# A change to a kernel

A Trainium2 kernel in Tile. Each change is traced through the code before it is run; then its result is given, and at the end why.

## The kernel

This version passes the check below.

~~~python
from contextlib import ExitStack
import concourse.bass as bass
import concourse.tile as tile
from concourse import mybir
from concourse._compat import with_exitstack
F32 = mybir.dt.float32
F32R = mybir.dt.float32r
I32 = mybir.dt.int32
U32 = mybir.dt.uint32
AF = mybir.ActivationFunctionType
ALU = mybir.AluOpType
AX = mybir.AxisListType
PS = bass.MemoryType.PSUM
DR = bass.MemoryType.DRAM
N, D, L, H, DH = 512, 256, 1601, 16, 16
E, HID = 8, 1024
NLT = 13
CH = [(0, 384), (384, 384), (768, 384), (1152, 449)]
LAG = 2
AHEAD = 3
BLK = 256
EPS = 1e-5
@with_exitstack
def gated_xattn_moe(ctx: ExitStack, tc, x, ctxT, g1, g2, wqT, wkT, wvT, woT, rwT, w1, w2, cmat, crow, out):
    nc = tc.nc
    B = x.shape[0]
    T = B * N
    CAP = T
    NROW = E * CAP + BLK
    NBLK = (2 * T + E * (BLK - 1)) // BLK
    def pe(ins):
        tc.keep_in_program_order(ins)
    xnt = nc.dram_tensor("xn_table", (T + 128, D), F32).ap()
    lst = nc.dram_tensor("slot_list", (NROW, 2), I32).ap()
    const = ctx.enter_context(tc.tile_pool(name="const", bufs=1))
    ident = const.tile([128, 128], F32, name="ident")
    nc.sync.dma_start(out=ident, in_=cmat[0])
    upper = const.tile([128, 128], F32, name="upper")
    nc.sync.dma_start(out=upper, in_=cmat[1])
    ones = const.tile([128, 128], F32, name="ones")
    nc.gpsimd.memset(ones, 1.0)
    rows = const.tile([128, 3, 64], F32, name="rows")
    nc.sync.dma_start(out=rows, in_=crow)
    iota8 = rows[:, 0, 0:E]
    ebase = rows[:, 1, 0:E]
    iotab = rows[:, 2, 0:NBLK]
    pidf = rows[:, 0, 63:64]
    mhalf = const.tile([128, 4], F32, name="mhalf")
    nc.gpsimd.memset(mhalf, -0.5)
    tg = const.tile([128, 2], F32, name="tg")
    nc.sync.dma_start(out=tg[:, 0:1], in_=g1.rearrange("(a b) -> a b", a=1).to_broadcast([128, 1]))
    nc.sync.dma_start(out=tg[:, 1:2], in_=g2.rearrange("(a b) -> a b", a=1).to_broadcast([128, 1]))
    nc.scalar.activation(tg, tg, AF.Tanh)
    cum = const.tile([128, E], F32, name="cum")
    nc.gpsimd.memset(cum, 0.0)
    actx = ExitStack()
    w = actx.enter_context(tc.tile_pool(name="w", bufs=1))
    ws = {}
    for nm, src in (("q", wqT), ("k", wkT), ("v", wvT), ("o", woT)):
        t = w.tile([128, 2, D], F32, name="w" + nm)
        nc.sync.dma_start(out=t, in_=src.rearrange("(k p) f -> p k f", p=128))
        ws[nm] = t
    rw = w.tile([128, 2, E], F32, name="rw")
    nc.sync.dma_start(out=rw, in_=rwT.rearrange("(k p) e -> p k e", p=128))
    li = w.tile([128, NROW // 128, 2], I32, name="li")
    nc.gpsimd.memset(li.rearrange("p a c -> p (a c)"), 0)
    nc.vector.tensor_scalar(li[:, :, 0], li[:, :, 0], pidf, float(T), ALU.add, ALU.add)
    nc.sync.dma_start(out=lst.rearrange("(a p) c -> p a c", p=128), in_=li)
    z = w.tile([128, D], F32, name="z")
    nc.gpsimd.memset(z, 0.0)
    nc.sync.dma_start(out=xnt[T:T + 128, :], in_=z)
    nc.sync.dma_start(out=out[T:T + 128, :], in_=z)
    NQ = 4
    qzs = []
    for i in range(NQ):
        t = w.tile([128, 4, N], F32R, name=f"qz{i}")
        nc.vector.memset(t.rearrange("p a n -> p (a n)").bitcast(F32), 0.0)
        qzs.append(t)
    vxs = []
    for i in range(2):
        t = w.tile([128, NLT, H, DH + 1], F32, name=f"vx{i}")
        nc.gpsimd.memset(t[:, :, :, DH], 1.0)
        vxs.append(t)
    NV = LAG + 2
    vps = []
    for i in range(NV):
        t = w.tile([128, 4, 32], F32, name=f"vp{i}")
        nc.gpsimd.memset(t.rearrange("p a n -> p (a n)"), 0.0)
        vps.append(t)
    dpool = actx.enter_context(tc.tile_pool(name="dscr", bufs=2, space=DR))
    cpool = actx.enter_context(tc.tile_pool(name="ctx", bufs=3))
    kstp = actx.enter_context(tc.tile_pool(name="kst", bufs=3))
    ktp = actx.enter_context(tc.tile_pool(name="kt", bufs=4))
    xp = actx.enter_context(tc.tile_pool(name="xp", bufs=1))
    sm = actx.enter_context(tc.tile_pool(name="sm", bufs=4))
    ep = actx.enter_context(tc.tile_pool(name="ep", bufs=LAG + 1))
    sps = actx.enter_context(tc.tile_pool(name="sps", bufs=3, space=PS))
    avp = actx.enter_context(tc.tile_pool(name="avp", bufs=1, space=PS))
    mps = actx.enter_context(tc.tile_pool(name="mps", bufs=1, space=PS))
    KT, QZ, XT = {}, {}, {}
    def misc(name):
        t = mps.tile([128, 512], F32, name=name, tag="misc")
        return t
    def layernorm(src, dst, nm):
        st = sm.tile([128, 4, 6], F32, name="st" + nm, tag="st", bufs=2)
        mv = sm.tile([128, 4, 2], F32, name="mv" + nm, tag="mv", bufs=2)
        for t in range(4):
            nc.vector.bn_stats(st[:, t, :], src[:, t, :])
            nc.vector.bn_aggr(mv[:, t, :], st[:, t, :])
        rs = sm.tile([128, 4], F32, name="rs" + nm, tag="rs", bufs=2)
        nm_ = sm.tile([128, 4], F32, name="nm" + nm, tag="nmn", bufs=2)
        nc.gpsimd.tensor_scalar(rs, mv[:, :, 1], EPS, None, ALU.add)
        nc.gpsimd.tensor_tensor(rs, rs, mhalf, ALU.pow)
        nc.gpsimd.tensor_scalar(nm_, mv[:, :, 0], -1.0, None, ALU.mult)
        for t in range(4):
            nc.gpsimd.tensor_scalar(dst[:, t, :], src[:, t, :], nm_[:, t:t + 1], rs[:, t:t + 1], ALU.add, ALU.mult)
    def transposed(src, dst, k, nm):
        ps = misc(nm)
        for t in range(4):
            pe(nc.tensor.transpose(ps[:, 128 * t:128 * t + 128], src[:, t, 128 * k:128 * k + 128], ident))
        nc.vector.tensor_copy(dst[:, k, :], ps)
    def prep(b):
        xt = xp.tile([128, 4, D], F32, name=f"x{b}", tag="x", bufs=2)
        nc.sync.dma_start(out=xt, in_=x[b].rearrange("(t p) d -> p t d", p=128))
        XT[b] = xt
        cts = []
        for c, (o, n) in enumerate(CH):
            ct = cpool.tile([128, 2, 449], F32, name=f"ct{b}_{c}", tag="ct")
            nc.sync.dma_start(out=ct[:, :, 0:n], in_=ctxT[b].rearrange("(k p) l -> p k l", p=128)[:, :, o:o + n])
            cts.append(ct)
            if c == 2:
                break
        xn = xp.tile([128, 4, D], F32, name=f"xn{b}", tag="xn")
        layernorm(xt, xn, f"a{b}")
        yield
        xnT = xp.tile([128, 2, N], F32, name=f"xnT{b}", tag="xnT")
        for k in range(2):
            transposed(xn, xnT, k, f"tp{b}_{k}")
            yield
        qd = dpool.tile([2, D, N], F32, name=f"qd{b}", tag="qd")
        for m in range(2):
            ps = misc(f"qp{b}_{m}")
            for k in range(2):
                pe(nc.tensor.matmul(ps, ws["q"][:, k, 128 * m:128 * m + 128], xnT[:, k, :], start=k == 0, stop=k == 1))
            qs = kstp.tile([128, 2, N], F32R, name=f"qs{b}_{m}", tag="kst")
            nc.scalar.activation(qs[:, 0, :], ps, AF.Copy, scale=-1.0 / 16.0)
            nc.vector.scalar_tensor_tensor(qs[:, 1, :], ps, -1.0 / 16.0, qs[:, 0, :].bitcast(F32), ALU.mult, ALU.subtract)
            nc.sync.dma_start(out=qd[:, 128 * m:128 * m + 128, :].rearrange("a p n -> p a n"), in_=qs.bitcast(F32))
            yield
        kd = dpool.tile([2, D, L], F32, name=f"kd{b}", tag="kd")
        vx = vxs[b % 2]
        for c, (o, n) in enumerate(CH):
            if c == 3:
                ct = cpool.tile([128, 2, 449], F32, name=f"ct{b}_{c}", tag="ct")
                nc.sync.dma_start(out=ct[:, :, 0:n], in_=ctxT[b].rearrange("(k p) l -> p k l", p=128)[:, :, o:o + n])
                cts.append(ct)
            ct = cts[c]
            for m in range(2):
                ps = misc(f"kp{b}_{c}_{m}")
                for k in range(2):
                    pe(nc.tensor.matmul(ps[:, 0:n], ws["k"][:, k, 128 * m:128 * m + 128], ct[:, k, 0:n], start=k == 0, stop=k == 1))
                ks = kstp.tile([128, 2, N], F32R, name=f"ks{b}_{c}_{m}", tag="kst")
                nc.scalar.copy(ks[:, 0, 0:n], ps[:, 0:n])
                nc.vector.tensor_tensor(ks[:, 1, 0:n], ps[:, 0:n], ks[:, 0, 0:n].bitcast(F32), ALU.subtract)
                nc.sync.dma_start(out=kd[:, 128 * m:128 * m + 128, o:o + n].rearrange("a p l -> p a l"), in_=ks[:, :, 0:n].bitcast(F32))
                yield
            lts = list(range(o // 128, o // 128 + 3)) + ([12] if c == 3 else [])
            for g in range(0, len(lts), 2):
                sub = lts[g:g + 2]
                ps = misc(f"vq{b}_{c}_{g}")
                for i, lt in enumerate(sub):
                    r = min(128, L - 128 * lt)
                    lo = 128 * lt - o
                    for k in range(2):
                        pe(nc.tensor.matmul(ps[0:r, 256 * i:256 * i + 256], ct[:, k, lo:lo + r], ws["v"][:, k, :], start=k == 0, stop=k == 1))
                rr = [min(128, L - 128 * lt) for lt in sub]
                if len(set(rr)) == 1:
                    nc.vector.tensor_copy(vx[0:rr[0], sub[0]:sub[0] + len(sub), :, 0:DH],
                                          ps[0:rr[0], 0:256 * len(sub)].rearrange("p (s h d) -> p s h d", s=len(sub), d=DH))
                else:
                    for i, lt in enumerate(sub):
                        nc.vector.tensor_copy(vx[0:rr[i], lt, :, 0:DH], ps[0:rr[i], 256 * i:256 * i + 256].rearrange("p (h d) -> p h d", d=DH))
                yield
        SRC[b] = (kd, qd)
    SRC = {}
    loaded = set()
    s_done = set()
    def load_heads():
        for b in SRC:
            for hg in range(4):
                if (b, hg) in loaded or (b > 0 and (b - 1, hg) not in s_done):
                    continue
                loaded.add((b, hg))
                kd, qd = SRC[b]
                kt = ktp.tile([128, 2, L], F32R, name=f"kt{b}_{hg}", tag="kt")
                qz = qzs[hg]
                for par in range(2):
                    for r in range(4):
                        p0 = 64 * par + 16 * r
                        s = kd[r // 2, 64 * hg:64 * hg + 64, :].rearrange("(p a d) l -> a d p l", p=2, a=2)[par]
                        nc.sync.dma_start(out=kt[p0:p0 + 16, :, :].bitcast(F32), in_=s)
                        s = qd[r % 2, 64 * hg:64 * hg + 64, :].rearrange("(p a d) n -> a d p n", p=2, a=2)[par]
                        nc.sync.dma_start(out=qz[p0:p0 + 16].rearrange("q (p a) n -> q a p n", a=2)[:, par].bitcast(F32), in_=s)
                KT[b, hg] = kt
                QZ[b, hg] = qz
                if b > 0:
                    return
    AN = {}
    def post_hg(b, hg, avs):
        if hg == 0:
            an = xp.tile([128, 4, D], F32, name=f"an{b}", tag="an")
            AN[b] = an
        ps = misc(f"avt{b}_{hg}")
        for t in range(4):
            pe(nc.tensor.transpose(ps[:, 128 * t:128 * t + 128], avs[:, 128 * t:128 * t + 128], ident))
        v = ps.rearrange("p (t j c) -> p t j c", t=4, j=4)
        rd = sm.tile([128, 4, 4], F32, name=f"rd{b}_{hg}", tag="rd", bufs=2)
        nc.vector.reciprocal(rd, v[:, :, :, DH])
        nc.vector.tensor_tensor(AN[b][:, :, 64 * hg:64 * hg + 64].rearrange("p t (j d) -> p t j d", d=DH), v[:, :, :, 0:DH],
                                rd.unsqueeze(3).to_broadcast([128, 4, 4, DH]), ALU.mult)
        yield
        if hg == 3:
            yield from post(b)
    def post(b):
        an, xt = AN[b], XT[b]
        anT = xp.tile([128, 2, N], F32, name=f"anT{b}", tag="xnT2")
        for k in range(2):
            transposed(an, anT, k, f"at{b}_{k}")
            yield
        x1 = xp.tile([128, 4, D], F32, name=f"x1{b}", tag="x1")
        for g in range(2):
            ps = misc(f"op{b}_{g}")
            for i in range(2):
                t = 2 * g + i
                for k in range(2):
                    pe(nc.tensor.matmul(ps[:, 256 * i:256 * i + 256], anT[:, k, 128 * t:128 * t + 128], ws["o"][:, k, :], start=k == 0, stop=k == 1))
            nc.vector.scalar_tensor_tensor(x1[:, 2 * g:2 * g + 2, :].rearrange("p a d -> p (a d)"), ps, tg[:, 0:1],
                                           xt[:, 2 * g:2 * g + 2, :].rearrange("p a d -> p (a d)"), ALU.mult, ALU.add)
            yield
        nc.sync.dma_start(out=out[N * b:N * b + N, :].rearrange("(t p) d -> p t d", p=128), in_=x1)
        xn = xp.tile([128, 4, D], F32, name=f"xm{b}", tag="an")
        layernorm(x1, xn, f"f{b}")
        nc.sync.dma_start(out=xnt[N * b:N * b + N, :].rearrange("(t p) d -> p t d", p=128), in_=xn)
        yield
        xnT = xp.tile([128, 2, N], F32, name=f"xmT{b}", tag="xnT2")
        for k in range(2):
            transposed(xn, xnT, k, f"xt{b}_{k}")
            yield
        ps = misc(f"lg{b}")
        for t in range(4):
            for k in range(2):
                pe(nc.tensor.matmul(ps[:, E * t:E * t + E], xnT[:, k, 128 * t:128 * t + 128], rw[:, k, :], start=k == 0, stop=k == 1))
        lg = sm.tile([128, 4, E], F32, name=f"lgs{b}", tag="lg", bufs=2)
        nc.vector.tensor_copy(lg.rearrange("p t e -> p (t e)"), ps[:, 0:4 * E])
        yield
        mx = sm.tile([128, 4, 8], F32, name=f"mx{b}", tag="mx", bufs=2)
        ix = sm.tile([128, 4, 8], U32, name=f"ix{b}", tag="ix", bufs=2)
        for t in range(4):
            nc.vector.max(mx[:, t, :], lg[:, t, :])
            nc.vector.max_index(ix[:, t, :], mx[:, t, :], lg[:, t, :])
        ixf = sm.tile([128, 2, 4], F32, name=f"ixf{b}", tag="ixf", bufs=2)
        nc.vector.tensor_copy(ixf, ix[:, :, 0:2].rearrange("p t k -> p k t"))
        oh = sm.tile([128, 2, 4, E], F32, name=f"oh{b}", tag="oh", bufs=2)
        for k in range(2):
            nc.vector.tensor_tensor(oh[:, k], iota8.unsqueeze(1).to_broadcast([128, 4, E]),
                                    ixf[:, k, :].unsqueeze(2).to_broadcast([128, 4, E]), ALU.is_equal)
        ms = sm.tile([128, 4, E], F32, name=f"ms{b}", tag="ms", bufs=2)
        nc.gpsimd.tensor_tensor(ms, oh[:, 0], oh[:, 1], ALU.add)
        cs = sm.tile([128, 4, E], F32, name=f"cs{b}", tag="cs", bufs=2)
        for t in range(4):
            nc.gpsimd.tensor_copy(cs[:, t, :], cum)
            nc.gpsimd.tensor_tensor(cum, cum, ms[:, t, :], ALU.add)
        yield
        ps = misc(f"rk{b}")
        for t in range(4):
            pe(nc.tensor.matmul(ps[:, E * t:E * t + E], upper, ms[:, t, :], start=True, stop=False))
            pe(nc.tensor.matmul(ps[:, E * t:E * t + E], ones, cs[:, t, :], start=False, stop=True))
        rk = sm.tile([128, 4, E], F32, name=f"rks{b}", tag="rk", bufs=2)
        nc.vector.tensor_tensor(rk, ps[:, 0:4 * E].rearrange("p (t e) -> p t e", e=E), ebase.unsqueeze(1).to_broadcast([128, 4, E]), ALU.add)
        yield
        for k in range(2):
            nc.gpsimd.tensor_tensor(oh[:, k], oh[:, k], rk, ALU.mult)
        df = sm.tile([128, 2, 4], F32, name=f"df{b}", tag="df", bufs=2)
        nc.vector.tensor_reduce(df, oh, AX.X, ALU.add)
        di = sm.tile([128, 8], I32, name=f"di{b}", tag="di", bufs=2)
        nc.vector.tensor_copy(di, df.rearrange("p k t -> p (k t)"))
        ee = sm.tile([128, 4], F32, name=f"ee{b}", tag="ee", bufs=2)
        nc.gpsimd.tensor_tensor(ee, mx[:, :, 1], mx[:, :, 0], ALU.subtract)
        nc.scalar.activation(ee, ee, AF.Exp)
        wt = sm.tile([128, 2, 4], F32, name=f"wt{b}", tag="wt", bufs=2)
        nc.gpsimd.tensor_scalar(wt[:, 0, :], ee, 1.0, None, ALU.add)
        nc.vector.reciprocal(wt[:, 0, :], wt[:, 0, :])
        nc.gpsimd.tensor_tensor(wt[:, 1, :], ee, wt[:, 0, :], ALU.mult)
        en = sm.tile([128, 8, 2], I32, name=f"en{b}", tag="en", bufs=2)
        nc.gpsimd.tensor_scalar(en[:, :, 1].bitcast(F32), wt.rearrange("p k t -> p (k t)"), tg[:, 1:2], None, ALU.mult)
        for t in range(4):
            nc.gpsimd.tensor_scalar(en[:, t::4, 0], pidf.to_broadcast([128, 2]), float(N * b + 128 * t), None, ALU.add)
        for i in range(8):
            nc.gpsimd.indirect_dma_start(out=lst, out_offset=bass.IndirectOffsetOnAxis(di[:, i:i + 1], 0),
                                         in_=en[:, i, :], in_offset=None, bounds_check=NROW - 1, oob_is_err=False)
            if i % 2:
                yield
    def run_all(g):
        for _ in g:
            pass
    work = []
    def step(n=1):
        for _ in range(n):
            while work:
                try:
                    next(work[0])
                    break
                except StopIteration:
                    work.pop(0)
    run_all(prep(0))
    load_heads()
    its = [(b, hg, lt) for b in range(B) for hg in range(4) for lt in range(NLT)]
    NP = 2 * len(its)
    S, ET = {}, {}
    av = [None]
    def rows_of(lt):
        return min(128, L - 128 * lt)
    def emit_s(p):
        if p >= NP:
            return
        b, hg, lt = its[p // 2]
        pr = p % 2
        r = rows_of(lt)
        s = sps.tile([128, 2, N], F32, name=f"s{p}", tag="s")
        S[p] = s
        for h in range(2):
            pe(nc.tensor.matmul(s[0:r, h, :], KT[b, hg][:, pr, 128 * lt:128 * lt + r], QZ[b, hg][:, 2 * pr + h, :], start=True, stop=True))
        if lt == NLT - 1 and pr == 1:
            s_done.add((b, hg))
    def emit_av(it):
        if it < 0 or it >= len(its):
            return
        b, hg, lt = its[it]
        r = rows_of(lt)
        if lt == 0:
            a = avp.tile([128, N], F32, name=f"av{it}", tag="av")
            av[0] = a
        for j in range(4):
            pe(nc.tensor.matmul(av[0][32 * j:32 * j + 32, :], vps[it % NV][0:r, j, :], ET[it][0:r, j, :], start=lt == 0, stop=lt == NLT - 1))
        del ET[it]
        if lt == NLT - 1:
            avs = sm.tile([128, N], F32, name=f"avs{it}", tag="avs", bufs=2)
            nc.scalar.copy(avs, av[0])
            work.insert(0, post_hg(b, hg, avs))
    for p in range(AHEAD):
        emit_s(p)
    for p in range(NP + 2 * LAG):
        it, pr = p // 2, p % 2
        if p < NP:
            b, hg, lt = its[it]
            r = rows_of(lt)
            if hg == 0 and lt == 0 and pr == 0 and b + 1 < B:
                work.append(prep(b + 1))
            if pr == 0:
                e = ep.tile([128, 4, N], F32, name=f"e{it}", tag="e")
                ET[it] = e
                rc = sm.tile([128, 4], F32, name=f"rc{it}", tag="rc")
            s = S.pop(p)
            nm = sm.tile([128, 2], F32, name=f"nm{p}", tag="nm")
            nc.vector.tensor_reduce(nm[0:r], s[0:r], AX.X, ALU.min)
            for h in range(2):
                j = 2 * pr + h
                nc.scalar.activation(ET[it][0:r, j, :], s[0:r, h, :], AF.Exp, bias=nm[0:r, h:h + 1], scale=-1.0, accum_out=rc[0:r, j:j + 1])
            if pr == 1:
                nc.vector.reciprocal(rc[0:r], rc[0:r])
                nc.gpsimd.tensor_tensor(vps[it % NV][0:r, :, 0:DH + 1], vxs[b % 2][0:r, lt, 4 * hg:4 * hg + 4, :],
                                        rc[0:r].unsqueeze(2).to_broadcast([r, 4, DH + 1]), ALU.mult)
        emit_s(p + AHEAD)
        if pr == 0:
            emit_av(it - LAG)
        else:
            step()
            load_heads()
    while work:
        step()
    actx.close()
    fctx = ExitStack()
    fc = fctx.enter_context(tc.tile_pool(name="fc", bufs=1))
    wp = fctx.enter_context(tc.tile_pool(name="fw", bufs=2))
    fp = fctx.enter_context(tc.tile_pool(name="fp", bufs=2))
    tps = fctx.enter_context(tc.tile_pool(name="tps", bufs=2, space=PS))
    hps = fctx.enter_context(tc.tile_pool(name="hps", bufs=3, space=PS))
    yps = fctx.enter_context(tc.tile_pool(name="yps", bufs=2, space=PS))
    ps = tps.tile([128, 512], F32, name="cnt", tag="t")
    pe(nc.tensor.matmul(ps[:, 0:E], ones, cum, start=True, stop=True))
    ci = fc.tile([128, E], I32, name="ci")
    nc.vector.tensor_scalar(ci, ps[:, 0:E], float(BLK - 1), None, ALU.add)
    nc.vector.tensor_scalar(ci, ci, 8, None, ALU.arith_shift_right)
    nb = fc.tile([128, E], F32, name="nb")
    nc.vector.tensor_copy(nb, ci)
    cb = fc.tile([128, E], F32, name="cb")
    nc.vector.tensor_copy(cb[:, 0:1], nb[:, 0:1])
    for e in range(1, E):
        nc.vector.tensor_tensor(cb[:, e:e + 1], cb[:, e - 1:e], nb[:, e:e + 1], ALU.add)
    be = fc.tile([128, NBLK], F32, name="be")
    bs = fc.tile([128, NBLK], F32, name="bs")
    tmp = fc.tile([128, NBLK], F32, name="tmp")
    nc.vector.memset(be, 0.0)
    nc.vector.memset(bs, 0.0)
    for e in range(E):
        nc.vector.tensor_scalar(tmp, iotab, cb[:, e:e + 1], None, ALU.is_ge)
        nc.vector.tensor_tensor(be, be, tmp, ALU.add)
        nc.vector.scalar_tensor_tensor(bs, tmp, nb[:, e:e + 1], bs, ALU.mult, ALU.add)
    nc.vector.tensor_tensor(bs, iotab, bs, ALU.subtract)
    nc.vector.tensor_scalar(bs, bs, float(BLK), None, ALU.mult)
    nc.vector.scalar_tensor_tensor(bs, be, float(CAP), bs, ALU.mult, ALU.add)
    bi = fc.tile([128, 2, NBLK], I32, name="bi")
    nc.vector.tensor_scalar(bi[:, 0, :], bs, float(E * CAP), None, ALU.min)
    nc.vector.tensor_scalar(bi[:, 1, :], be, float(E - 1), None, ALU.min)
    st = {}
    sp_last = [None]
    def pin_sp(n0):
        for ins in list(nc.cur_bb.bb.instructions)[n0:]:
            if ins.engine == mybir.EngineType.SP:
                if sp_last[0] is not None:
                    tc.add_manual_dep(ins, sp_last[0], mybir.DependencyInfo(mybir.DependencyClass.NoSync, mybir.DependencyReason.DATA), reason="order")
                sp_last[0] = ins.name
    def load(i):
        n0 = len(nc.cur_bb.bb.instructions)
        row = nc.sync.value_load(bi[0:1, 0, i:i + 1], min_val=0, max_val=E * CAP)
        ex = nc.sync.value_load(bi[0:1, 1, i:i + 1], min_val=0, max_val=E - 1)
        ids = fp.tile([128, 2, 2], I32, name=f"ids{i}", tag="ids", bufs=4)
        nc.sync.dma_start(out=ids, in_=lst[bass.DynSlice(row, BLK), :].rearrange("(s p) c -> p s c", p=128))
        wa = wp.tile([128, 2, HID], F32, name=f"wa{i}", tag="wa")
        nc.sync.dma_start(out=wa, in_=w1[bass.DynSlice(ex, 1), :, :].rearrange("o (k p) h -> p (o k) h", p=128))
        wb = wp.tile([128, 8, D], F32, name=f"wb{i}", tag="wb")
        nc.sync.dma_start(out=wb, in_=w2[bass.DynSlice(ex, 1), :, :].rearrange("o (k p) h -> p (o k) h", p=128))
        pin_sp(n0)
        xr = fp.tile([128, 2, D], F32, name=f"xr{i}", tag="xr")
        for s in range(2):
            nc.gpsimd.indirect_dma_start(out=xr[:, s, :], out_offset=None, in_=xnt, in_offset=bass.IndirectOffsetOnAxis(ids[:, s, 0:1], 0),
                                         bounds_check=T + 127, oob_is_err=False)
        was = wp.tile([128, 2, 2, HID], F32R, name=f"was{i}", tag="was")
        wbs = wp.tile([128, 2, 8, D], F32R, name=f"wbs{i}", tag="wbs")
        for src, dst in ((wa.rearrange("p k h -> p (k h)"), was.rearrange("p a k h -> p a (k h)")),
                         (wb.rearrange("p k h -> p (k h)"), wbs.rearrange("p a k h -> p a (k h)"))):
            nc.scalar.copy(dst[:, 0, :], src)
            nc.gpsimd.tensor_tensor(dst[:, 1, :], src, dst[:, 0, :].bitcast(F32), ALU.subtract)
        st[i] = (ids, xr, was, wbs)
    def xpose(i):
        ids, xr, was, wbs = st[i]
        ps = tps.tile([128, 512], F32, name=f"xps{i}", tag="t")
        for k in range(2):
            for s in range(2):
                pe(nc.tensor.transpose(ps[:, 256 * k + 128 * s:256 * k + 128 * s + 128], xr[:, s, 128 * k:128 * k + 128], ident))
        xs = fp.tile([128, 2, 2, BLK], F32R, name=f"xs{i}", tag="xs")
        nc.vector.tensor_copy(xs[:, 0].rearrange("p k n -> p (k n)"), ps)
        nc.vector.tensor_tensor(xs[:, 1].rearrange("p k n -> p (k n)"), ps, xs[:, 0].rearrange("p k n -> p (k n)").bitcast(F32), ALU.subtract)
        st[i] = (ids, xs, was, wbs)
    def gemm1(i):
        ids, xs, was, wbs = st[i]
        hs = fp.tile([128, 2, 8, BLK], F32R, name=f"hs{i}", tag="hs")
        for g in range(4):
            ps = hps.tile([128, 2, BLK], F32, name=f"hp{i}_{g}", tag="h")
            for u in range(2):
                m = 2 * g + u
                n = 0
                for k in range(2):
                    for a, c in ((0, 0), (0, 1), (1, 0)):
                        pe(nc.tensor.matmul(ps[:, u, :], was[:, a, k, 128 * m:128 * m + 128], xs[:, c, k, :], start=n == 0, stop=n == 5))
                        n += 1
            gl = fp.tile([128, 2, BLK], F32, name=f"gl{i}_{g}", tag="gl", bufs=3)
            nc.scalar.activation(gl, ps, AF.Gelu)
            nc.vector.tensor_copy(hs[:, 0, 2 * g:2 * g + 2, :], gl)
            nc.vector.tensor_tensor(hs[:, 1, 2 * g:2 * g + 2, :], gl, hs[:, 0, 2 * g:2 * g + 2, :].bitcast(F32), ALU.subtract)
        st[i] = (ids, hs, wbs)
    def gemm2(i):
        ids, hs, wbs = st.pop(i)
        ps = yps.tile([128, 2, D], F32, name=f"yp{i}", tag="y")
        ys = fp.tile([128, 2, D], F32, name=f"ys{i}", tag="ys")
        for s in range(2):
            n = 0
            for k in range(8):
                for a, c in ((0, 0), (0, 1), (1, 0)):
                    pe(nc.tensor.matmul(ps[:, s, :], hs[:, a, k, 128 * s:128 * s + 128], wbs[:, c, k, :], start=n == 0, stop=n == 23))
                    n += 1
            nc.vector.tensor_scalar(ys[:, s, :], ps[:, s, :], ids[:, s, 1:2].bitcast(F32), None, ALU.mult)
            nc.gpsimd.indirect_dma_start(out=out, out_offset=bass.IndirectOffsetOnAxis(ids[:, s, 0:1], 0), in_=ys[:, s, :], in_offset=None,
                                         bounds_check=T + 127, oob_is_err=True, compute_op=ALU.add)
    load(0)
    xpose(0)
    load(1)
    gemm1(0)
    for i in range(NBLK):
        if i + 1 < NBLK:
            xpose(i + 1)
            gemm1(i + 1)
        gemm2(i)
        if i + 2 < NBLK:
            load(i + 2)
    fctx.close()
_INS = ["x", "ctx_1024", "g_xattn", "g_ffn", "L0_xattn_Wq", "L0_xattn_Wk", "L0_xattn_Wv", "L0_xattn_Wo", "L0_ffn_router_w", "L0_ffn_w1", "L0_ffn_w2"]
def _layout(inputs):
    import numpy as np
    c = np.ascontiguousarray
    B = inputs["x"].shape[0]
    a = {
        "x": c(inputs["x"]),
        "ctxT": c(np.transpose(inputs["ctx_1024"], (0, 2, 1))),
        "g1": c(inputs["g_xattn"]),
        "g2": c(inputs["g_ffn"]),
        "wqT": c(np.transpose(inputs["L0_xattn_Wq"])),
        "wkT": c(np.transpose(inputs["L0_xattn_Wk"])),
        "wvT": c(np.transpose(inputs["L0_xattn_Wv"])),
        "woT": c(np.transpose(inputs["L0_xattn_Wo"])),
        "rwT": c(np.transpose(inputs["L0_ffn_router_w"])),
        "w1": c(inputs["L0_ffn_w1"]),
        "w2": c(inputs["L0_ffn_w2"]),
    }
    cm = np.zeros((2, 128, 128), np.float32)
    cm[0] = np.eye(128)
    cm[1] = np.triu(np.ones((128, 128)), 1)
    cr = np.zeros((128, 3, 64), np.float32)
    cr[:, 0, 0:E] = np.arange(E)
    cr[:, 0, 63] = np.arange(128)
    cr[:, 1, 0:E] = np.arange(E) * (B * N)
    cr[:, 2, :] = np.arange(64)
    a["cmat"], a["crow"] = cm, cr
    return a
def kernel(**inputs):
    import numpy as np
    import concourse.bacc as bacc
    from concourse.bass_utils import run_bass_kernel_spmd
    arrays = _layout({k: np.asarray(inputs[k]) for k in _INS})
    B = arrays["x"].shape[0]
    nc = bacc.Bacc("TRN2", target_bir_lowering=False, num_devices=1)
    args = [nc.dram_tensor(k, a.shape, mybir.dt.from_np(a.dtype), kind="ExternalInput").ap() for k, a in arrays.items()]
    o = nc.dram_tensor("out", (B * N + 128, D), F32, kind="ExternalOutput").ap()
    with tile.TileContext(nc) as tc:
        gated_xattn_moe(tc, *args, o)
    r = run_bass_kernel_spmd(nc, [arrays], core_ids=[0])
    return r.results[0]["out"][:B * N].reshape(B, N, D)
~~~

## The check

Each version is built for the chip and then run in the instruction-level simulator with its race detector on. The run must end, and the outputs must be finite and agree with the reference within bounds. A version can fail by a data race, a semaphore race, a deadlock, NaN or inf, wrong values, a read of memory that it has not written, or a refusal by the build. The simulator fills memory that was never written with NaN and refuses most reads of bytes that still belong to an earlier tile. Tile gives a tile its slot at its first write; tiles of one tag take their slots in the order in which the code first writes them, while other ready work may be reordered; a deadlock over slots is found when the kernel is built.

## Change 1, to the kernel above

~~~diff
--- before.py
+++ after.py
@@ -89,7 +89,7 @@
         vps.append(t)
     dpool = actx.enter_context(tc.tile_pool(name="dscr", bufs=2, space=DR))
     cpool = actx.enter_context(tc.tile_pool(name="ctx", bufs=3))
-    kstp = actx.enter_context(tc.tile_pool(name="kst", bufs=3))
+    kstp = actx.enter_context(tc.tile_pool(name="kst", bufs=2))
     ktp = actx.enter_context(tc.tile_pool(name="kt", bufs=4))
     xp = actx.enter_context(tc.tile_pool(name="xp", bufs=1))
     sm = actx.enter_context(tc.tile_pool(name="sm", bufs=4))
@@ -119,6 +119,9 @@
         for t in range(4):
             pe(nc.tensor.transpose(ps[:, 128 * t:128 * t + 128], src[:, t, 128 * k:128 * k + 128], ident))
         nc.vector.tensor_copy(dst[:, k, :], ps)
+    def split(src, dst, n):
+        nc.gpsimd.tensor_scalar(dst[:, 0, 0:n], src[:, 0:n], 1.0, 0.0, ALU.mult, ALU.add)
+        nc.gpsimd.tensor_tensor(dst[:, 1, 0:n], src[:, 0:n], dst[:, 0, 0:n].bitcast(F32), ALU.subtract)
     def prep(b):
         xt = xp.tile([128, 4, D], F32, name=f"x{b}", tag="x", bufs=2)
         nc.sync.dma_start(out=xt, in_=x[b].rearrange("(t p) d -> p t d", p=128))
@@ -142,11 +145,14 @@
             ps = misc(f"qp{b}_{m}")
             for k in range(2):
                 pe(nc.tensor.matmul(ps, ws["q"][:, k, 128 * m:128 * m + 128], xnT[:, k, :], start=k == 0, stop=k == 1))
+                if k == 0:
+                    yield -0.9
+            qr = kstp.tile([128, N], F32, name=f"qr{b}_{m}", tag="kraw", bufs=2)
+            nc.scalar.activation(qr, ps, AF.Copy, scale=-1.0 / 16.0)
             qs = kstp.tile([128, 2, N], F32R, name=f"qs{b}_{m}", tag="kst")
-            nc.scalar.activation(qs[:, 0, :], ps, AF.Copy, scale=-1.0 / 16.0)
-            nc.vector.scalar_tensor_tensor(qs[:, 1, :], ps, -1.0 / 16.0, qs[:, 0, :].bitcast(F32), ALU.mult, ALU.subtract)
+            split(qr, qs, N)
             nc.sync.dma_start(out=qd[:, 128 * m:128 * m + 128, :].rearrange("a p n -> p a n"), in_=qs.bitcast(F32))
-            yield
+            yield 0.9
         kd = dpool.tile([2, D, L], F32, name=f"kd{b}", tag="kd")
         vx = vxs[b % 2]
         for c, (o, n) in enumerate(CH):
@@ -159,11 +165,14 @@
                 ps = misc(f"kp{b}_{c}_{m}")
                 for k in range(2):
                     pe(nc.tensor.matmul(ps[:, 0:n], ws["k"][:, k, 128 * m:128 * m + 128], ct[:, k, 0:n], start=k == 0, stop=k == 1))
+                    if k == 0:
+                        yield -0.7
+                kr = kstp.tile([128, N], F32, name=f"kr{b}_{c}_{m}", tag="kraw", bufs=2)
+                nc.scalar.copy(kr[:, 0:n], ps[:, 0:n])
                 ks = kstp.tile([128, 2, N], F32R, name=f"ks{b}_{c}_{m}", tag="kst")
-                nc.scalar.copy(ks[:, 0, 0:n], ps[:, 0:n])
-                nc.vector.tensor_tensor(ks[:, 1, 0:n], ps[:, 0:n], ks[:, 0, 0:n].bitcast(F32), ALU.subtract)
+                split(kr, ks, n)
                 nc.sync.dma_start(out=kd[:, 128 * m:128 * m + 128, o:o + n].rearrange("a p l -> p a l"), in_=ks[:, :, 0:n].bitcast(F32))
-                yield
+                yield 0.7
             lts = list(range(o // 128, o // 128 + 3)) + ([12] if c == 3 else [])
             for g in range(0, len(lts), 2):
                 sub = lts[g:g + 2]
@@ -173,6 +182,8 @@
                     lo = 128 * lt - o
                     for k in range(2):
                         pe(nc.tensor.matmul(ps[0:r, 256 * i:256 * i + 256], ct[:, k, lo:lo + r], ws["v"][:, k, :], start=k == 0, stop=k == 1))
+                    if i == 0 and len(sub) > 1:
+                        yield -0.9
                 rr = [min(128, L - 128 * lt) for lt in sub]
                 if len(set(rr)) == 1:
                     nc.vector.tensor_copy(vx[0:rr[0], sub[0]:sub[0] + len(sub), :, 0:DH],
@@ -180,7 +191,7 @@
                 else:
                     for i, lt in enumerate(sub):
                         nc.vector.tensor_copy(vx[0:rr[i], lt, :, 0:DH], ps[0:rr[i], 256 * i:256 * i + 256].rearrange("p (h d) -> p h d", d=DH))
-                yield
+                yield 0.9
         SRC[b] = (kd, qd)
     SRC = {}
     loaded = set()
@@ -206,6 +217,7 @@
                 if b > 0:
                     return
     AN = {}
+    scattered = [False]
     def post_hg(b, hg, avs):
         if hg == 0:
             an = xp.tile([128, 4, D], F32, name=f"an{b}", tag="an")
@@ -234,9 +246,11 @@
                 t = 2 * g + i
                 for k in range(2):
                     pe(nc.tensor.matmul(ps[:, 256 * i:256 * i + 256], anT[:, k, 128 * t:128 * t + 128], ws["o"][:, k, :], start=k == 0, stop=k == 1))
+                if i == 0:
+                    yield -0.9
             nc.vector.scalar_tensor_tensor(x1[:, 2 * g:2 * g + 2, :].rearrange("p a d -> p (a d)"), ps, tg[:, 0:1],
                                            xt[:, 2 * g:2 * g + 2, :].rearrange("p a d -> p (a d)"), ALU.mult, ALU.add)
-            yield
+            yield 0.9
         nc.sync.dma_start(out=out[N * b:N * b + N, :].rearrange("(t p) d -> p t d", p=128), in_=x1)
         xn = xp.tile([128, 4, D], F32, name=f"xm{b}", tag="an")
         layernorm(x1, xn, f"f{b}")
@@ -296,22 +310,34 @@
         for t in range(4):
             nc.gpsimd.tensor_scalar(en[:, t::4, 0], pidf.to_broadcast([128, 2]), float(N * b + 128 * t), None, ALU.add)
         for i in range(8):
-            nc.gpsimd.indirect_dma_start(out=lst, out_offset=bass.IndirectOffsetOnAxis(di[:, i:i + 1], 0),
-                                         in_=en[:, i, :], in_offset=None, bounds_check=NROW - 1, oob_is_err=False)
-            if i % 2:
-                yield
+            sc = nc.gpsimd.indirect_dma_start(out=lst, out_offset=bass.IndirectOffsetOnAxis(di[:, i:i + 1], 0),
+                                              in_=en[:, i, :], in_offset=None, bounds_check=NROW - 1, oob_is_err=False)
+            if scattered[0]:
+                tc.declare_no_dep(sc.ins, group="slots", reason="every row of the list is written by one scatter")
+            tc.add_to_no_dep_group("slots", sc.ins)
+            scattered[0] = True
+            yield 0.3
     def run_all(g):
         for _ in g:
             pass
-    work = []
-    def step(n=1):
-        for _ in range(n):
-            while work:
-                try:
-                    next(work[0])
-                    break
-                except StopIteration:
-                    work.pop(0)
+    work, late = [], []
+    credit = [0.0]
+    cur = [None]
+    def step():
+        credit[0] = min(credit[0] + 0.85, 1.5)
+        while credit[0] > 0:
+            if cur[0] is None:
+                if not work and not late:
+                    return
+                cur[0] = (work or late)[0]
+            try:
+                c = next(cur[0])
+                credit[0] -= 0.45 if c is None else abs(c)
+                if c is None or c > 0:
+                    cur[0] = None
+            except StopIteration:
+                (work if cur[0] in work else late).remove(cur[0])
+                cur[0] = None
     run_all(prep(0))
     load_heads()
     its = [(b, hg, lt) for b in range(B) for hg in range(4) for lt in range(NLT)]
@@ -346,7 +372,7 @@
         if lt == NLT - 1:
             avs = sm.tile([128, N], F32, name=f"avs{it}", tag="avs", bufs=2)
             nc.scalar.copy(avs, av[0])
-            work.insert(0, post_hg(b, hg, avs))
+            work.append(post_hg(b, hg, avs))
     for p in range(AHEAD):
         emit_s(p)
     for p in range(NP + 2 * LAG):
@@ -355,7 +381,7 @@
             b, hg, lt = its[it]
             r = rows_of(lt)
             if hg == 0 and lt == 0 and pr == 0 and b + 1 < B:
-                work.append(prep(b + 1))
+                late.append(prep(b + 1))
             if pr == 0:
                 e = ep.tile([128, 4, N], F32, name=f"e{it}", tag="e")
                 ET[it] = e
@@ -376,7 +402,7 @@
         else:
             step()
             load_heads()
-    while work:
+    while work or late:
         step()
     actx.close()
     fctx = ExitStack()
~~~

### Trace

1. Hunks in order.
 - `kst` pool goes from 3 to 2 buffers.
 - New `split` helper: two gpsimd ops on a raw SBUF tile into `dst[:, 0]` and `dst[:, 1]`.
 - Q path: yield inside the k loop, new `qr` tile (tag `kraw`, bufs=2), then `split`.
 - K path: the same with `kr`. V path and `post`: yields after i == 0, holding the `misc` bank.
 - Scatter: no-dep group "slots" over the DMAs into `lst`, one yield per DMA.
 - `step` becomes a credit scheme with `cur`, `work`, `late`; `post_hg` is appended, not inserted in front; `prep` goes to `late`; the drain tests both lists.

2. Space. `kst` is 2·512·4 = 4096 bytes per buffer, so 12288 falls to 8192. `kraw` is 512·4·2 = 4096 bytes in the same pool. The sum is 12288 again. PSUM is unaltered: `s` takes 2 banks × 3, `av` 1, `misc` 1, which makes 8.

3. Operands of `split`. GpSimd cannot reach PSUM, as the Trainium skill says under PSUM. Here `src` is `qr` or `kr` in SBUF, filled by ACT from `ps`; `dst` is `qs` or `ks` in SBUF. All are legal. Widths: Q uses n = 512 throughout; K writes `kr[:, 0:n]` with n = 384 or 449 and reads `src[:, 0:n]`, so no unwritten column is read.

4. Values. Old: hi = F32R rounding of ps·(−1/16), lo = ps·(−1/16) − hi. New: raw = ps·(−1/16) in F32, hi = raw·1+0 written as F32R, lo = raw − hi. The scale is a power of two, so raw has the same bits. The passing code already lets gpsimd write an F32R tile at `dst[:, 1, :]` of `was`. Hi and lo still sum to raw, and the consumers `kd[r // 2]` and `qd[r % 2]` are untouched.

5. Can another generator take the single `misc` bank between k == 0 and k == 1? After a yield, `cur[0]` is cleared only by `c is None or c > 0`; negative yields keep the same generator. Each positive or None yield comes after the evacuation of `ps` has been emitted. Between the halves PE runs `s` and `av` matmuls, which lie in other banks, so `first_mm` of those clears no bit of `misc` (zero region is the bank, per the Trainium skill on PSUM). V's second group starts in the same bank only after the first group's k = 1, and its columns 0..255 keep their data. The same holds for `op`.

6. First trips of `step`. Credit 0 → 0.85; `prep(1)` yields None (0.45), 0.40 left; transposes yield None, −0.05. Next step: 0.80, second transposes, 0.35; Q k = 0 yields −0.9, credit −0.55, `cur` kept. Next: 0.30, k = 1 plus split, +0.9, credit −0.60. Next: 0.25, and so on. Each step adds 0.85, so negative credit recovers and the final drain ends; `StopIteration` removes the generator from whichever list holds it.

7. Is `prep(b+1)` done in time? `emit_s` for the next batch first runs at p = 101 of the batch, before that iteration's step, so `load_heads` must have the heads by iteration 49: 50 steps, 42.5 credit. Cost of `prep`: 3·0.45 = 1.35; Q 2·1.8 = 3.6; K 8·1.4 = 11.2; V three chunks at 1.8+0.9 plus 3.6 = 11.7; total 27.85. Work ahead of it in a middle batch: `post_hg` four times 1.8, `post` 0.9+3.6+0.45+0.9+0.45·3+8·0.3 = 9.6, so 39.25 in all. That is below 42.5, about 47 steps. In batch 0 the sum is only 29.2, about 35 steps. `SRC[b]` is set before heads are asked for, and head 0 loads on the next `load_heads` call. Heads 1 to 3 follow `s_done`, at one per call, long before their own use.

8. Slots under the new order. `an` has one buffer: an0, xm0, an1. With FIFO `work`, `post(0)` finishes its reads of xm0 before `post_hg(1, 0)` writes an1, so the order is safer than the front insertion. `avs` has two buffers and arrives every 13 iterations; `post_hg(b,3)` transposes it early, so the third `avs` finds a free slot.

9. `x` has two buffers. Could x(b+1) wait for x(b−1), last read in `post(b−1)` while PE already has transposes of xn(b+1) ahead? For B ≥ 3, step 0 of batch b emits `prep(b+1)` and its transposes before `post_hg(b−1,3)` arrives at iteration 2. The old code does likewise: LN at iteration 0, PE transposes at iteration 1, `post_hg` at iteration 2. The same cycle would already sit in the version that passes, so the drawn B cannot be one that meets it. B is not printed; B ≤ 2 fits. With that, x0 and x1 have a slot each.

10. A cycle through `kraw` and `kst`? PE for the next `misc` needs ACT's copy; ACT needs a `kraw` slot freed by gpsimd's split two tiles back; gpsimd needs a `kst` slot freed by a sync DMA two tiles back. Each edge points to earlier program work. The kt loads on sync wait for PE matmuls already emitted, since `s_done` is set at emission. No cycle forms.

11. Scatters. Do two write the same row? Destination is expert base + exclusive rank from `upper` plus running `cum`; the two picks of one token go to different experts, so all rows differ. Each row is written once, hence no lost update between unordered DMAs. Does each still follow the fill of `lst`? The first is left with its ordinary dependency on the fill; `scattered[0]` is then true and later ones shed only edges to group members as written. Later ones also issue from the same gpsimd queue behind the first one's wait.

12. Does the final read `lst[bass.DynSlice(row, BLK), :]` wait for all scatters? It is not in the group, so nothing waives its dependencies. Whether the tracker holds every group writer, or only the latest, is builder code not printed. The lines themselves waive only scatter against scatter. Tiles `en` and `di` are ordinary tiles with their readers tracked.

13. Weighing. Bank holding, credit budget, slots, space and operands all close. The riskiest new access is the set of unordered writes into `lst` followed by the read in `load`; distinct `di` rows and the ungrouped reader close it, with the tracker's bookkeeping as the remaining doubt. The forecast is a pass; a data race on `lst` is the runner-up.

Verdict before the run: it passes the check (chance of passing: 82 in 100).

### Result

The version deadlocked.

~~~text
DeadlockException: Deadlock detected!
Tile x2_1838 (needed by I-1839, InstDMACopy from kernel.py::127) is waiting for a slot of tag 'x' of pool 'xp' (bufs=2); all of that tag's slots are held by x0_144, x1_417.
Tile e54_1913 (needed by I-1917, InstActivation from kernel.py::394) is waiting for a slot of tag 'e' of pool 'ep' (bufs=3); all of that tag's slots are held by e51_1794, e52_1816, e53_1882.
Tile ct2_3_2983 (needed by I-2984, InstDMACopy from kernel.py::161) is waiting for a slot of tag 'ct' of pool 'ctx' (bufs=3); all of that tag's slots are held by ct2_0_1840, ct2_1_1842, ct2_2_1844.
If the tiles on a line above must be live at the same time, raise bufs= for their tag or give some of them another tag.
  line 560, in kernel: with tile.TileContext(nc) as tc:
~~~

## Trying a fix

Step 9 met this cycle: x2 waits for x0, and x1 holds the other slot. Iteration 52's `step` takes prep(2) from `late` before iteration 53 appends post_hg(0,3). The repair queues `prep` at `lt == LAG - 1`; a third x buffer would cost 4096 more bytes.

~~~diff
--- before.py
+++ after.py
@@ -381,5 +381,5 @@
             b, hg, lt = its[it]
             r = rows_of(lt)
-            if hg == 0 and lt == 0 and pr == 0 and b + 1 < B:
+            if hg == 0 and lt == LAG - 1 and pr == 0 and b + 1 < B:
                 late.append(prep(b + 1))
             if pr == 0:
~~~

`emit_av` appends post_hg(b-1,3) in the same pass, before the next `step`, and `work` goes ahead of `late`, so every reader of x(b-1) precedes prep(b+1). Budget: credit 1.5 at iteration 1 plus 48 times 0.85 is 42.3, against 39.25, so the heads should load near iteration 46, before 50. The scatters in group "slots" and the later read of `lst` never reached the race detector and remain the main doubt. Chance of passing: 75 in 100.

The patched version passed the check.

The run bears out the order: the version now builds, and group "slots" passes the race detector. Only the simulator ran it, not a chip. The patch cures the fault. It gives up the step in which `prep` could start beside the end of the previous batch, and delays prep(1) too, which had a free slot. `step` could instead hold `prep` back until the earlier `post` is done. The credit budget held, but no run isolated it.

## Why change 1 failed

The rule comes from the check's statement of Tile: a tile waits for a free slot of its tag, while `pe(...)` fixes the order on PE. Where PE work needs the new tile, the slot may not wait for work that stands behind that PE work. Before the change, one resume stopped at the first `yield`, after the layernorm and before any transpose, and `work.insert(0, ...)` then put the earlier batch's `post_hg` and `post` in front.

On a chip. The build stops while the instructions are being ordered, so no program exists and nothing reaches a chip.

The trace in hindsight. Step 9 drew the very cycle, then dismissed it: "The old code does likewise: LN at iteration 0, PE transposes at iteration 1, `post_hg` at iteration 2." The count is off by one. Index 51 is reached by `emit_av(it - LAG)` at 53, offset 1, in the `pr == 0` half, before that iteration's `step()`. The old transposes therefore came after `post(0)`. From the false likeness it inferred "B ≤ 2 fits", which a tile of batch 2 in the message refutes.

Step 6 ran credit only from 0 and not at the second append, where idle trips had raised it to 1.5. That is enough for three resumes at 0.45 and one more at 0.9, so both transposes and the first Q matmul are issued in a single step.

Step 7's total stands, but it put all 9.6 of `post` work ahead of `prep`, though `work` is empty at that append. In the patched version that order holds. Step 10's edges through `kraw` and `kst` do point to earlier work, but its "No cycle forms" holds for those edges alone: the edge through the slot of `x` points to later work.

Step 12's doubt about `lst` touches lines the patched version keeps, and that version passed. Step 13's claim that slots close rests on step 9 and is false, and its runner-up, a race on `lst`, is not what failed.

To carry over. When a scheduler of generators gains credits or a second queue, run it at the trip where the next batch's load is queued, with the credit it can hold there. Check that no in-order PE work depending on that load is issued before the work that frees its tile slot.
